# A change to a kernel

A Trainium2 kernel in raw Bass. Each change is traced through the code before it is run; then its result is given, and at the end why.

## The inputs

From the reference program:

~~~python
kernel_name = 'mk_conv_preact_d4_conv_nchw32_r2_b2d618'
~~~

The reference program's inputs, by name, type and shape:

~~~text
x: float32 [4, 32, 256, 256]
L0_conv_weight: float32 [32, 32, 3, 3]
L0_conv_bias: float32 [32]
L1_conv_weights1: float32 [32, 32, 32, 32]
L1_conv_weights2: float32 [32, 32, 32, 32]
L2_conv_conv_w: float32 [32, 32]
L2_conv_conv_b: float32 [32]
L3_conv_conv_w: float32 [1152, 201]
L3_conv_bn_gamma: float32 [1152]
L3_conv_bn_beta: float32 [1152]
L3_conv_bn_mean: float32 [1152]
L3_conv_bn_var: float32 [1152]
~~~

## The kernel

This version passes the check below. Parts that the changes do not touch are left out, as marked.

~~~python
from contextlib import ExitStack
import concourse.bass as bass
from concourse import mybir
ALU = mybir.AluOpType
ACT = mybir.ActivationFunctionType
AX = mybir.AxisListType
F32 = mybir.dt.float32
BF16 = mybir.dt.bfloat16
F32R = mybir.dt.float32r
ds = bass.ds
B, C, H, W = 4, 32, 256, 256
P = 128
HO, WO = H // 2, W // 2
PW = WO + 2
IMG_N = (HO + 2) * PW
MODES = 32
RT = 4
NT = HO // RT
TILE = RT * WO
NPOOL = 5
KW = 52
TAPS3 = 9
FEAT = C * 3
EPS = 1e-5
NCH, CR = 8, 16
CN = CR * WO
L1PE = NT + 8 + 2
# ... lines 28 to 34 stand in the diff
MIX_ROWS = 20
MAXV = 127.0
MAGIC = 12582912.0
MAX_ROWS = [(0, 0), (0, 2), (2, 0), (2, 2), (1, 0), (1, 2), (0, 1), (2, 1), (1, 1)]
CST = {}
_n = 0
# ... lines 41 to 51 left out
def build(nc, x, w0, b0, w2, b2, mixw, w3a, w3b, bn, cst, out):
    with ExitStack() as ctx:
        def sb(name, n, dt=F32):
            return ctx.enter_context(nc.sbuf_tensor(name, [P, n], dt))
        def sem(name):
            return ctx.enter_context(nc.semaphore(name))
        work_at = -(-nc.sbuf_base // 32) * 32
        work = sb("work", ARENA)
        workr = nc.alloc_sbuf_tensor_at("workr", [P, ARENA], F32R, offset=work_at)
        img = sb("img", IMG_N)
        consts = sb("consts", CST_N)
        w0q = sb("w0q", 288, BF16)
        taps0 = sb("taps0", 9 * P, BF16)
# ... lines 65 to 74 stand in the diff
            return grid[:, ds(r, n), c:c + w]
        def tile4(ap):
            return ap.rearrange("p (r w) -> p r w", w=WO)
        def cs(name, p0=0, p1=P):
            return consts[p0:p1, CST[name][0]:CST[name][1]]
        def wk(off, n, p0=0, p1=P):
            return work[p0:p1, off:off + n]
# ... lines 82 to 88 stand in the diff
        amax2, adiag, invs, cscale = col(2), col(2), col(2), col(1)
        a0, o0, ab = col(4), col(4), col(2)
# ... lines 91 to 104 stand in the diff
        w3_lo = [wkr(21280 + 1152 * k, 1152) for k in range(2)]
        q16 = work[:, 0:IMG_N // 2].bitcast(BF16)
        qgrid = q16.rearrange("p (r w) -> p r w", w=PW)
        ybuf = [wk(8450 + 2048 * k, 2048) for k in range(2)]
        tb = [wk(12546 + 512 * k, 512) for k in range(2)]
        xt = wk(0, 16384)
        dft_a = wk(16384, 4096)
        ostack = wk(16384, 4096)
        rrow = wk(20480, 64)
        lrow = wk(20544, 256)
        spec = wk(20800, C * MODES)
        wr = [wk(at, 1024) for at in (21824, 22848, 0, 1024, 16384, 17408, 18432, 19456)]
        mixed = wk(2048, 512)
        mixed2 = wk(21824, 1024)
        gsp = wk(0, 16384).rearrange("p (r m) -> p r m", m=P)
        win = wk(0, 5 * HO)
        p25 = wk(640, 25)
        pg = wk(672, 25)
        filt = wk(700, 25)
        w2s = wk(728, C)
        fdiag = wk(760, 25 * C)
        fbc = wk(1560, 25 * C)
        edge_t = wk(2360, 9 * 25)
        taps2 = wk(2600, 9 * P)
        taps2h, taps2l = wkr(3760, 9 * P), wkr(4912, 9 * P)
        striph = [wkr(6064 + 2 * STRIP * k, STRIP) for k in range(2)]
        stripl = [wkr(6064 + 2 * STRIP * k + STRIP, STRIP) for k in range(2)]
        r_t = [wk(4 * 9 * PW * k, 4 * 9 * PW) for k in range(2)]
        s1_t = wk(9360, 2 * 9 * PW)
        s2_t = wk(11700, 2 * 8 * PW)
        f1_t = wk(13784, 2 * TILE)
# ... lines 136 to 142 stand in the diff
        s_xa = [sem(f"s_xa{k}") for k in range(2)]
# ... lines 144 to 152 stand in the diff
        s_conv0, s_t0, s_x1 = sem("s_conv0"), sem("s_t0"), sem("s_x1")
        s_gnin, s_gnps, s_ve, s_sd, s_rstd = sem("s_gnin"), sem("s_gnps"), sem("s_ve"), sem("s_sd"), sem("s_rstd")
        s_l1pe, s_l1act, s_l1dve = sem("s_l1pe"), sem("s_l1act"), sem("s_l1dve")
        s_row, s_rowps, s_spec = sem("s_row"), sem("s_rowps"), sem("s_spec")
        s_w = [sem(f"s_mixw{k}") for k in range(8)]
        s_prodv, s_prod, s_mix, s_dup, s_ost, s_gz = sem("s_prodv"), sem("s_prod"), sem("s_mix"), sem("s_dup"), sem("s_ost"), sem("s_gz")
        s_inv, s_inva, s_invd, s_y1, s_x2 = sem("s_inv"), sem("s_inva"), sem("s_invd"), sem("s_y1"), sem("s_x2")
        s_pg, s_filt, s_fdiag, s_fsp, s_fbc, s_taps = (sem("s_pg"), sem("s_filt"), sem("s_fdiag"), sem("s_fsp"),
                                                       sem("s_fbc"), sem("s_taps"))
        s_conv2, s_x3, s_edge = sem("s_conv2"), sem("s_x3"), sem("s_edge")
        s_gn3, s_gnd = sem("s_gn3"), sem("s_gnd")
        s_mxp, s_mxr, s_mxz, s_mxd = sem("s_mxp"), sem("s_mxr"), sem("s_mxz"), sem("s_mxd")
        s_striph, s_stripl, s_ones = sem("s_striph"), sem("s_stripl"), sem("s_ones")
        s_inr = [sem(f"s_inr{k}") for k in range(2)]
        s_odd = [sem(f"s_odd{k}") for k in range(2)]
        s_w5, s_parts, s_gn0, s_mxl = sem("s_w5"), sem("s_parts"), sem("s_gn0"), sem("s_mxl")
# ... lines 169 to 175 stand in the diff
            eng.sem_inc(s_held, 1)
        V, A, G, T = nc.vector, nc.scalar, nc.gpsimd, nc.tensor
        sbk = psum[:, SMALL_BANK, :]
        class Chain:
            def __init__(self, eng, s, base):
                self.eng, self.s, self.base, self.n = eng, s, base, 0
            def __call__(self, ins):
                self.n += 1
                ins.then_inc(self.s, 1)
                self.eng.wait_ge(self.s, self.base + self.n)
# ... lines 186 to 191 stand in the diff
            chunks = x.rearrange("b p (i n) -> p b i n", n=4096)
            sp.sem_inc(s_minmax, 2)
            sp.sem_inc(s_sums, 2)
            with sp.Fori(0, B) as b:
                for i in range(4):
# ... lines 197 to 234 stand in the diff
                        hold(sp, s_l1pe, b * L1PE + (NT + 8))
                    if k == 4:
                        hold(sp, s_l1pe, b * L1PE + (NT + 10))
                    sp.dma_start(wr[k], mixw[:, 1024 * k:1024 * k + 1024]).then_inc(s_w[k], 16)
                for n, k in enumerate(WR_DONE):
                    hold(sp, s_mix, b * 16 + (n + 1))
# ... lines 241 to 247 left out
                def load_rows(u8):
                    for jj in range(3):
                        m2, off = (0, 1) if jj == 1 else (1, jj // 2)
                        sp.dma_start(
                            s1_t[32 * jj:32 * jj + 32, :].rearrange("p (q n) -> p q n", q=2)[:, :, 0:9 * PW - 2],
                            byq[:, 2 * m2:2 * m2 + 2, ds(u8 * PW + off, 9 * PW - 2)]).then_inc(s_ins, 16)
                    for i in range(3):
                        m1, off = (0, PW) if i == 1 else (1, PW * (i // 2))
                        sp.dma_start(
                            s2_t[32 * i:32 * i + 32, :].rearrange("p (q n) -> p q n", q=2),
                            byq[:, m1:m1 + 3:2, ds(u8 * PW + off, 8 * PW)]).then_inc(s_ins, 16)
                def load_pixels(u8, k):
                    for n in range(4):
                        sp.dma_start(r_t[k][32 * n:32 * n + 32, :].rearrange("p (q n) -> p q n", q=4),
                                     byq[:, :, ds(u8 * PW, 9 * PW)]).then_inc(s_inr[k], 16)
                def load_maxima(t4, k):
                    sp.dma_start(zh[k][96:96 + 3 * TAPS3, :].bitcast(F32), mx_dram[:, ds(t4 * WO, TILE)]
                                 ).then_inc(s_odd[k], 16)
                def load_next(j, p):
                    u8 = j * (2 * RP) + RP * (p + 1)
                    hold(sp, s_fmax, b * NT + j * 4 + (2 * p + 2))
                    load_rows(u8)
                    hold(sp, s_pd, b * (9 * NT) + j * 36 + (18 * p + 18))
                    load_pixels(u8, (p + 1) % 2)
                    for k in range(2):
                        hold(sp, s_y3, b * (9 * NT) + j * 36 + (18 * p + 9 * k + 9))
                        load_maxima(u8 + RT * k, k)
                for e in range(NCH):
                    sp.wait_ge(s_gn3, b * NCH + (e + 1))
                    r0 = 0 if e == 0 else 1 + CR * e
                    r1 = HO + 2 if e == NCH - 1 else 1 + CR * (e + 1)
                    sp.dma_start(gn_dram[:, r0 * PW:r1 * PW], img[:, r0 * PW:r1 * PW]
                                 ).then_inc(s_gn0 if e == 0 else s_gnd, 16)
# ... lines 281 to 287 stand in the diff
                for n, (i, jj) in enumerate(MAX_ROWS):
                    q, r0, c0 = 2 * (jj != 1) + (i != 1), int(i == 0), int(jj == 0)
# ... lines 290 to 295 stand in the diff
                    load_maxima(RT * k, k)
                hold(sp, s_gnd, b * (16 * (NCH - 1)) + 16 * (NCH - 1))
                with sp.Fori(0, NPAIR // 2 - 1) as j:
# ... lines 299 to 313 stand in the diff
            pe.wait_ge(s_amax, 1)
# ... lines 315 to 321 stand in the diff
            with pe.Fori(0, B) as b:
                with pe.Fori(0, NCH) as e:
                    for v in range(4):
                        if v == 0:
                            pe.wait_ge(s_q, b * (NCH + 1) + e + 1)
                        if v == 3:
# ... lines 328 to 334 stand in the diff
                group_stats(b, 0)
                pe.wait_ge(s_x1, b * NT + (NT + 2))
                pe.wait_ge(s_w5, 16 * 14)
                for g in range(NT):
                    if g >= 4:
                        pe.wait_ge((s_l1act, s_l1dve)[g % 2], b * 20 + (g // 2 - 1))
                    for r in range(RT):
                        mm = T.transpose(bank(2 + g % 4)[:, P * r:P * r + P], image_row(RT * g + r + 1), cs("ident"))
                    mm.then_inc(s_l1pe, 1)
                dw = cs("dftw").rearrange("p (m f) -> p m f", m=2)
                for g in range(8):
# ... lines 346 to 351 left out
                    for c in range(8):
                        for m2 in range(2):
                            at = (64 * m2 + 32 * m1 + c0 + c) * HO
                            mm = T.matmul(bank(2 + g % 4)[:, 64 * c:64 * c + 64], xt[:, at:at + HO], dw[:, m2, :],
                                          start=(m2 == 0), stop=(m2 == 1))
                    mm.then_inc(s_l1pe, 1)
# ... lines 358 to 365 left out
                for h in range(2):
                    for m1 in range(2):
                        for s in range(2):
                            mm = T.matmul(bank(2 + h), hc[:, m1, s, :], av[:, m1, 16 * h:16 * h + 16, s, :],
                                          start=(m1 + s == 0), stop=(m1 + s == 2))
                    mm.then_inc(s_l1pe, 1)
                for g in range(16):
# ... lines 373 to 377 left out
                    for o in range(2):
                        at = P * (2 * g + o)
                        mm = T.matmul(bank(2 + g % 4)[:, 256 * o:256 * o + 256], ostack[:, at:at + P], cs("idfth"),
                                      start=True, stop=True)
                    mm.then_inc(s_inv, 1)
                pe.wait_ge(s_inva, b * 16 + 16)
                pe.wait_ge(s_invd, b * 16 + 16)
                for g in range(NT):
                    if g >= 4:
                        pe.wait_ge(s_x2, b * NT + (g - 3))
                    for r in range(RT):
                        mm = T.matmul(bank(2 + g % 4)[:, P * r:P * r + P], gsp[:, RT * g + r, :], cs("idftw"),
                                      start=True, stop=True)
                    mm.then_inc(s_y1, 1)
# ... lines 392 to 394 left out
                T.matmul(sbk[:, 32:33], w2r[:, :], pb, start=True, stop=True).then_inc(s_filt, 1)
                pe.wait_ge(s_fdiag, b + 1)
                for h in range(2):
                    mm = T.matmul(bank(4 + h)[:, 0:400], ones_row[0:C, :], fdiag[0:C, 400 * h:400 * h + 400],
                                  start=True, stop=True)
                mm.then_inc(s_fsp, 1)
                hold(pe, s_taps, b + 1)
                with pe.Fori(0, NT // 4) as j:
                    for v in range(4):
# ... lines 404 to 407 left out
                        hi, lo = (t[v // 2].rearrange("p (r w) -> p r w", w=PW) for t in (striph, stripl))
                        for s in range(9):
                            r0, c0 = (v % 2) * RT + s // 3, s % 3
                            for n, (wt, img_part) in enumerate(((taps2h, hi), (taps2h, lo), (taps2l, hi))):
                                mm = T.matmul(bank(2 + v), wt[:, P * s:P * s + P],
                                              img_part[:, r0:r0 + RT, c0:c0 + WO],
                                              start=(s + n == 0), stop=(s + n == 10))
                        mm.then_inc(s_conv2, 1)
                group_stats(b, 2)
                for g in range(NT):
                    if g % 4 == 0:
                        pe.wait_ge(s_gn3, b * NCH + (g // 4 + 1))
                    if g >= 4:
                        pe.wait_ge(s_mxr, b * NT + (g - 3))
                    for r in range(RT):
                        mm = T.transpose(bank(2 + g % 4)[:, P * r:P * r + P], image_row(RT * g + r + 1), cs("ident"))
                    mm.then_inc(s_mxp, 1)
                pe.wait_ge(s_mxr, b * NT + NT)
                for q in range(4):
                    mm = T.transpose(bank(0)[:, P * q:P * q + P], mxt[:, P * q:P * q + P], cs("ident"))
                mm.then_inc(s_mxp, 1)
                with pe.Fori(0, NT // 2) as j:
                    for k in range(2):
# ... lines 431 to 433 left out
                        for n in range(9):
                            m = 9 * k + n
                            pe.wait_ge(s_pd, b * (9 * NT) + j * 18 + (m + 13))
                            for i, (ft, kr) in enumerate(((xh, P), (xh, P), (xl, P), (yl, P), (zh, 125))):
                                mm = T.matmul(bank(m % 6), w5[i][0:kr, P * n:P * n + P], ft[k][0:kr, :],
                                              start=(i == 0), stop=(i == 4))
# ... lines 440 to 445 stand in the diff
                for i in range(4):
                    act.wait_ge(s_xa[i % 2], b * 32 + (16 * (i // 2) + 16))
                    act.wait_ge(s_ident, b * 4 + (i + 1))
                    A.activation(junk[0], xa[i % 2], ACT.Identity, accum_out=sm[:, ds(b * 4 + i, 1)]).then_inc(s_ident, 1)
                    act.wait_ge(s_sums, b * 4 + (i + 2))
# ... lines 451 to 474 stand in the diff
                        act.wait_ge(s_l1pe, b * L1PE + j * 4 + (2 * k + 1))
                        A.copy(xt.rearrange("p (m r) -> p m r", r=HO)[:, :, ds(j * (4 * RT) + 2 * RT * k, RT)],
                               psum[:, 2 + 2 * k, :].rearrange("p (r m) -> p m r", r=RT)).then_inc(s_l1act, 1)
                for g in range(0, 8, 2):
                    act.wait_ge(s_l1pe, b * L1PE + (NT + g + 1))
                    A.copy(dft_a[:, 512 * g:512 * g + 512], psum[:, 2 + g % 4, :]).then_inc(s_l1act, 1)
                def clear(r0, r1, half):
                    p0 = 64 * half
                    A.copy(gsp[p0:p0 + 64, r0:r1, 64 - p0:128 - p0],
                           zero[p0:p0 + 64, :].unsqueeze(1).to_broadcast([64, r1 - r0, 64])).then_inc(s_gz, 1)
                act.wait_ge(s_l1pe, b * L1PE + (NT + 8))
                clear(MIX_ROWS, HO, 0)
                clear(MIX_ROWS, HO, 1)
# ... lines 488 to 491 left out
                for g in range(16):
                    act.wait_ge(s_inv, b * 16 + (g + 1))
                    A.copy(gsp[0:64, :, 0:64].rearrange("p r (m o) -> p o m r", m=2)[:, 2 * g:2 * g + 2, :, :],
                           psum[0:64, 2 + g % 4, :].rearrange("p (o m r) -> p o m r", o=2, m=2)).then_inc(s_inva, 1)
                root(b, 1)
                act.wait_ge(s_fsp, b + 1)
                for h in range(2):
                    A.copy(fbc[:, 400 * h:400 * h + 400], psum[:, 4 + h, 0:400]).then_inc(s_fbc, 1)
                def strip_high(r, k):
                    A.copy(striph[k], img[:, ds(r * PW, STRIP)]).then_inc(s_striph, 1)
                strip_high(0, 0)
                strip_high(RP, 1)
                with act.Fori(0, NT // 4 - 1) as j:
# ... lines 505 to 507 left out
                root(b, 2)
                act.wait_ge(s_rstd, b + 1)
                for e in range(NCH):
                    A.activation(rows(1 + CR * e, CR), rows(1 + CR * e, CR), ACT.Identity, bias=nmr, scale=rstd
                                 ).then_inc(s_gn3, 1)
                act.wait_ge(s_mxp, b * (NT + 1) + (NT + 1))
                A.copy(mz[:, 0:512], psum[:, 0, :]).then_inc(s_mxz, 1)
                A.copy(mz[:, 1024:1536], psum[:, 0, :]).then_inc(s_mxz, 1)
                def high(j, k, free=True):
                    if free:
                        act.wait_ge(s_y3, b * (9 * NT) + j * 18 + (9 * k - 9))
                    act.wait_ge(s_fmax, b * NT + j * 2 + 2)
                    at = slice(TILE * k, TILE * k + TILE)
# ... lines 521 to 556 stand in the diff
                    for k in range(8):
# ... lines 558 to 579 stand in the diff
                    V.tensor_reduce(mx[:, ds(b * 4 + i, 1)], xa[i % 2], AX.X, ALU.max)
                    V.tensor_reduce(mn[:, ds(b * 4 + i, 1)], xa[i % 2], AX.X, ALU.min).then_inc(s_minmax, 1)
            v.wait_ge(s_minmax, 2 + 16)
            v.wait_ge(s_sums, 2 + 16)
            v.wait_ge(s_const, 16 * 7)
# ... lines 585 to 596 stand in the diff
            pre(V.tensor_reduce(st8[:, 4:8], by_batch(sq), AX.X, ALU.add))
            V.tensor_scalar(st8, st8, 1.0 / (HO * WO), None, ALU.mult).then_inc(s_mom0, 1)
            v.wait_ge(s_mom0ps, 1)
            pre(V.tensor_copy(mu0, sbk[:, 0:4]))
            pre(V.tensor_tensor(ve0, mu0, mu0, ALU.mult))
            pre(V.tensor_tensor(ve0, sbk[:, 4:8], ve0, ALU.subtract))
            V.tensor_scalar(ve0, ve0, 0.0, EPS, ALU.max, ALU.add).then_inc(s_var0, 1)
            v.wait_ge(s_root0, 1)
            rsqrt(pre, rs0, ve0, sd0, a0)
            pre(V.tensor_tensor(tmp4, tmp4, mu0, ALU.subtract))
            pre(V.tensor_tensor(tmp5, mu0, tmp5, ALU.subtract))
            pre(V.tensor_tensor(tmp4, tmp4, tmp5, ALU.max))
            pre(V.tensor_tensor(tmp4, tmp4, rs0, ALU.mult))
            pre(V.tensor_reduce(amax2[:, 0:1], tmp4, AX.X, ALU.max))
            V.tensor_reduce(amax2[:, 1:2], w0f, AX.X, ALU.max, apply_absolute_value=True).then_inc(s_amax, 1)
            v.wait_ge(s_amaxps, 1)
            pre(V.tensor_reduce(tmp1[0:2, :], sbk[0:2, 128:256], AX.X, ALU.max))
# ... lines 614 to 621 left out
            pre(V.tensor_tensor(o0, mu0, a0, ALU.mult))
            pre(V.tensor_scalar(o0, o0, -1.0, None, ALU.mult))
            pre(V.tensor_scalar(w0f, w0f, invs[:, 1:2], MAXV, ALU.mult, ALU.min))
            pre(V.tensor_scalar(w0f, w0f, -MAXV, MAGIC, ALU.max, ALU.add))
            pre(V.tensor_scalar(w0q[:, :], w0f, MAGIC, None, ALU.subtract))
            def place_taps(taps, radius, one):
                ts = taps.rearrange("p (dy dx n o) -> p dy dx n o", dy=3, dx=3, n=4)
                for m2 in range(2):
                    for m1 in range(2):
                        for n2 in range(2):
                            for n1 in range(2):
                                dy, ky, ny = shifts(radius, m1, n1)
                                dx, kx, nx = shifts(radius, m2, n2)
                                p0 = 64 * m2 + 32 * m1
                                last = one(ts[p0:p0 + 32, dy + 1:dy + 1 + ny, dx + 1:dx + 1 + nx, 2 * n2 + n1, :],
                                           p0, ky, ny, kx, nx)
                return last
# ... lines 639 to 658 stand in the diff
            v.wait_ge(s_parts, 1)
            v.wait_ge(s_mx0, 16)
            with v.Fori(0, B) as b:
                link = Chain(v, s_link, b * LINKS)
                def group_norm(g):
                    link(V.bn_aggr(mv, bnst[:, :]))
                    link(V.tensor_tensor(tmp1, mv[:, 0:1], mv[:, 0:1], ALU.mult))
                    V.tensor_tensor(mv[:, 1:2], mv[:, 1:2], tmp1, ALU.add).then_inc(s_gnin, 1)
# ... lines 667 to 669 left out
                    link(V.tensor_tensor(ve, mom[:, 1:2], tmp1, ALU.subtract))
                    V.tensor_scalar(ve, ve, 0.0, EPS, ALU.max, ALU.add).then_inc(s_ve, 1)
                    v.wait_ge(s_sd, b * 3 + (g + 1))
                    rsqrt(link, rstd, ve, sd, tmp1)
                def stats(r, t):
                    link_n = bnst[:, ds(t * 6, 6)] if not isinstance(t, int) else bnst[:, 6 * t:6 * t + 6]
                    return V.bn_stats(link_n, rows(r, RT))
                V.tensor_copy(ab[:, 0:1], a0[:, ds(b, 1)])
# ... lines 678 to 697 stand in the diff
                link(V.tensor_tensor(tmp1, mom[:, 0:1], rstd, ALU.mult))
                link(V.tensor_scalar(lrow[0:C, 0:128], ones_row[0:C, :], rstd[0:C, :], None, ALU.mult))
                V.tensor_scalar(lrow[0:C, 128:256], cs("dcmask", 0, C), tmp1[0:C, :], None, ALU.mult).then_inc(s_row, 1)
                with v.Fori(0, NT // 4) as j:
                    for k in range(2):
                        v.wait_ge(s_l1pe, b * L1PE + j * 4 + (2 * k + 2))
                        V.tensor_copy(xt.rearrange("p (m r) -> p m r", r=HO)[:, :, ds(j * (4 * RT) + (2 * RT * k + RT), RT)],
                                      psum[:, 3 + 2 * k, :].rearrange("p (r m) -> p m r", r=RT)).then_inc(s_l1dve, 1)
                for g in range(1, 8, 2):
                    v.wait_ge(s_l1pe, b * L1PE + (NT + g + 1))
                    V.tensor_copy(dft_a[:, 512 * g:512 * g + 512], psum[:, 2 + g % 4, :]).then_inc(s_l1dve, 1)
# ... lines 709 to 716 left out
                V.tensor_tensor(sp3[:, :, 0], sp3[:, :, 0], rrow[:, C:2 * C], ALU.subtract).then_inc(s_spec, 1)
# ... lines 718 to 744 left out
                with v.Fori(0, NT // 4) as j:
                    for k in range(4):
                        r = rows(j * (4 * RT) + (k * RT + 1), RT)
                        v.wait_ge(s_y1, b * NT + j * 4 + (k + 1))
                        V.tensor_tensor(r, tile4(psum[:, 2 + k, :]), r, ALU.add).then_inc(s_x2, 1)
                        v.wait_ge(s_x2, b * NT + j * 4 + (k + 1))
                        V.bn_stats(bnst[:, ds(j * 24 + 6 * k, 6)], r).then_inc(s_link, 1)
# ... lines 752 to 775 left out
                V.tensor_scalar(pg, p25, pa, pb, ALU.mult, ALU.subtract).then_inc(s_pg, 1)
# ... lines 777 to 795 left out
                V.tensor_tensor(taps2l, taps2, taps2h.bitcast(F32), ALU.subtract).then_inc(s_taps, 1)
                def add_conv2(t, v4, fix=None):
                    r0 = t * RT + 1
                    r = rows(r0, RT)
                    v.wait_ge(s_conv2, b * NT + t + 1)
                    V.scalar_tensor_tensor(out=r, in0=tile4(psum[:, 2 + v4, :]), scalar=be[:, 0:1], in1=r,
                                           op0=ALU.add, op1=ALU.add).then_inc(s_x3, 1)
# ... lines 803 to 814 left out
                    V.bn_stats(at, r).then_inc(s_link, 1)
# ... lines 816 to 853 left out
                def maxima(j, p, step):
# ... lines 855 to 862 left out
                    if step == 2:
                        v.wait_ge(s_half, base + 1)
                        V.tensor_tensor(f1, f1, s1[0:FEAT, 1, 1:RP + 1, 0:WO], ALU.max).then_inc(s_fmax, 1)
                    if step == 3:
                        v.wait_ge(s_half, base + 2)
                        V.tensor_tensor(f2, f2, s2[0:FEAT, 1, :, 1:WO + 1], ALU.max).then_inc(s_fmax, 1)
                def low(j, p, k, f):
                    low_, high_, src = ((xl, xh, f1_t), (yl, zh, f2_t))[f]
                    v.wait_ge(s_hi, b * (5 * NT) + j * 20 + (10 * p + 5 * k + f + 1))
                    V.tensor_tensor(low_[k][0:FEAT, :], src[0:FEAT, TILE * k:TILE * k + TILE],
                                    high_[k][0:FEAT, :].bitcast(F32), ALU.subtract).then_inc(s_lo, 1)
                def pair(j, p, more=True):
                    rv = r_t[p].rearrange("p (q r w) -> p q r w", q=4, w=PW)
                    v.wait_ge(s_inr[p], b * (32 * NPAIR) + j * 64 + 64)
                    for m in range(18):
# ... lines 878 to 882 left out
                        if n6 == 0:
                            v.wait_ge(s_two, b * NT + j * 4 + (2 * p + k6 + 1))
                        else:
                            v.wait_ge(s_acc, b * (8 * NT) + j * 32 + (16 * p + 8 * k6 + n6 + 8))
                        V.scalar_tensor_tensor(
                            out=tile4(pd_t[m % 6]), in0=tile4(psum[:, m % 6, :]), scalar=0.0,
                            in1=rv[:, q, y0:y0 + RT, x0:x0 + WO], op0=ALU.max, op1=ALU.mult).then_inc(s_pd, 1)
                        if n == 2:
                            v.wait_ge(s_pd, b * (9 * NT) + j * 36 + (18 * p + 9 * k + 20))
                            two = pd_t[(9 * k + 1) % 6]
                            V.tensor_tensor(two, pd_t[(9 * k) % 6], two, ALU.add).then_inc(s_two, 1)
# ... lines 894 to 905 left out
                V.tensor_tensor(mz[:, 512:1024], psum[:, 0, :], mz[:, 0:512].bitcast(F32), ALU.subtract
                                ).then_inc(s_mxl, 1)
                maxima(0, 0, 2)
                maxima(0, 0, 3)
                for f in range(2):
                    low(0, 0, 0, f)
                with v.Fori(0, NPAIR // 2 - 1) as j:
                    pair(j, 0)
# ... lines 914 to 920 stand in the diff
    t = np.zeros((P, CST_N), np.float64)
    def put(name, a):
        t[0:a.shape[0], CST[name][0]:CST[name][1]] = a
    p = np.arange(P)
    put("ident", np.eye(P))
# ... lines 926 to 968 left out
def kernel(x, L0_conv_weight, L0_conv_bias, L1_conv_weights1, L1_conv_weights2, L2_conv_conv_w, L2_conv_conv_b,
# ... lines 970 to 987 left out
    bn = columns(np.stack([np.asarray(L3_conv_bn_gamma), np.asarray(L3_conv_bn_beta),
# ... lines 989 to 1001 left out
~~~

## The check

Each version is built for the chip and then run in the instruction-level simulator with its race detector on. The run must end, and the outputs must be finite and agree with the reference within bounds. A version can fail by a data race, a semaphore race, a deadlock, NaN or inf, wrong values, a read of memory that it has not written, or a refusal by the build. The simulator fills memory that was never written with NaN and refuses most reads of bytes that still belong to an earlier tile. The race detector takes semaphore waits and drains, with what follows from them, as order. Queue order serves between TensorE's matmuls and transposes, except in the row-tile case below; on another engine it does not order a compute instruction's write after an earlier compute instruction's read, whatever the distance. It also counts as data races, when nothing orders them, two engines on one PSUM bank and 32-partition quadrant, reads included; two matmuls from different row tiles of one tiling mode into one bank and quadrant; and two Pool instructions in which different Q7 cores both read or both write the same 16 partitions, the cores being counted from each operand's start partition. A wait on an engine's compute instruction covers its earlier compute instructions. Most reads of SBUF or PSUM bytes last written under another tensor's name are refused, padding included.

## Change 1, to the kernel above

~~~diff
--- before.py
+++ after.py
@@ -28,7 +28,7 @@
 NPAIR = NT // 2
 RP = 2 * RT
 STRIP = (RP + 2) * PW
-ARENA = 24064
+ARENA = 25088
 LINKS = 152
 WR_DONE = (1, 0, 4, 6, 2, 3, 5, 7)
 WR_DVE = (1, 4, 6)
@@ -65,10 +65,11 @@
         w2r = sb("w2r", P)
         w5 = [sb(f"w5_{n}", 9 * P, F32R) for n in range(5)]
         bnst = sb("bnst", NT * 6)
-        small = sb("small", 160)
+        small = sb("small", 240)
         psum = ctx.enter_context(nc.psum_tensor("psum", [P, 8, 512], F32))
         SMALL_BANK = 6
         gn_dram = nc.dram_tensor("gn_dram", (P, IMG_N), F32, kind="Internal").ap()
+        bn_dram = nc.dram_tensor("bn_dram", (2, 9 * P), F32, kind="Internal").ap()
         mx_dram = nc.dram_tensor("mx_dram", (3 * TAPS3, HO * WO), F32, kind="Internal").ap()
         grid = img[:, :].rearrange("p (r w) -> p r w", w=PW)
         def rows(r, n, c=1, w=WO):
@@ -82,7 +83,7 @@
         used = [0]
         def col(n=1):
             used[0] += n
-            assert used[0] <= 160
+            assert used[0] <= 240
             return small[:, used[0] - n:used[0]]
         mx, mn, sm, sq = col(16), col(16), col(16), col(16)
         st8, mu0, rs0, ve0, sd0, tmp4, tmp5 = col(8), col(4), col(4), col(4), col(4), col(4), col(4)
@@ -91,14 +92,15 @@
         mv, mom, ve, sd, rstd, tmp1, nmr, std = col(2), col(2), col(1), col(1), col(1), col(1), col(1), col(1)
         pa, pb, bp, b0c, b2c = col(1), col(1), col(1), col(1), col(1)
         be = col(9)
+        bnc, bnsc = col(4 * TAPS3), col(2 * TAPS3)
+        bnv, bnr, bnt = col(TAPS3), col(TAPS3), col(TAPS3)
         ones_row = sb("ones_row", P)
         zero = sb("zero", 64)
         def wkr(off, n):
             return workr[:, off:off + n]
         xa = [wk(4096 * k, 4096) for k in range(2)]
         junk = [wk(8192 + 2048 * k, 2048).bitcast(BF16) for k in range(2)]
-        bnrow = [wk(1152 * k, 1152) for k in range(8)]
-        zrow = wk(9216, 3 * 1152)
+        scale_row = wk(12288, 1152)
         w3_raw = [wk(16384 + 1152 * k, 1152) for k in range(2)]
         w0f = wk(18688, 288)
         w3_hi = [wkr(18976 + 1152 * k, 1152) for k in range(2)]
@@ -136,7 +138,7 @@
         f2_t = wk(14808, 2 * TILE)
         xh, xl, yl, zh = ([wkr(15832 + TILE * (4 * k + n), TILE) for k in range(2)] for n in range(4))
         pd_t = [wk(19928 + 512 * k, 512) for k in range(6)]
-        acc_t = [wk(23000 + 512 * k, 512) for k in range(2)]
+        acc_t = [wk(23000 + 512 * k, 512) for k in range(4)]
         mxt = wk(19928, 512)
         mz = wkr(20440, 3 * 512)
         s_const, s_fill = sem("s_const"), sem("s_fill")
@@ -144,9 +146,9 @@
         s_minmax, s_sums = sem("s_minmax"), sem("s_sums")
         s_mom0, s_mom0ps, s_var0, s_root0 = sem("s_mom0"), sem("s_mom0ps"), sem("s_var0"), sem("s_root0")
         s_amax, s_amaxps, s_adiag, s_adps = sem("s_amax"), sem("s_amaxps"), sem("s_adiag"), sem("s_adps")
-        s_bnrow, s_bnvar, s_bnroot, s_w3, s_biasrow = (sem("s_bnrow"), sem("s_bnvar"), sem("s_bnroot"),
-                                                       sem("s_w3"), sem("s_biasrow"))
-        s_zero, s_mx0 = sem("s_zero"), sem("s_mx0")
+        s_bnc, s_bnvar, s_bnroot, s_bnsc, s_bnd, s_bnrow, s_w3 = (
+            sem("s_bnc"), sem("s_bnvar"), sem("s_bnroot"), sem("s_bnsc"), sem("s_bnd"), sem("s_bnrow"), sem("s_w3"))
+        s_mx0 = sem("s_mx0")
         s_pre, s_link = sem("s_pre"), sem("s_link")
         s_x = [sem(f"s_chunk{e}") for e in range(NCH)]
         s_ab, s_y, s_clip, s_q = sem("s_ab"), sem("s_y"), sem("s_clip"), sem("s_q")
@@ -169,7 +171,7 @@
         s_ins, s_half, s_fmax, s_hi, s_lo, s_two = (sem("s_ins"), sem("s_half"), sem("s_fmax"),
                                                            sem("s_hi"), sem("s_lo"), sem("s_two"))
         s_y3, s_pd, s_acc = sem("s_y3"), sem("s_pd"), sem("s_acc")
-        s_out = [sem(f"s_out{k}") for k in range(2)]
+        s_out = [sem(f"s_out{k}") for k in range(4)]
         s_held, s_res, s_ident = sem("s_held"), sem("s_res"), sem("s_ident")
         def hold(eng, s, value):
             eng.wait_ge(s, value)
@@ -186,6 +188,8 @@
         block = ctx.enter_context(nc.Block())
         @block.sync
         def _(sp):
+            sp.dma_start(bnc.rearrange("p (r n) -> p r n", n=TAPS3), bn.rearrange("r (p n) -> p r n", n=TAPS3)
+                         ).then_inc(s_bnc, 16)
             for dst, src in ((consts[:, :], cst), (w0f, w0), (b0c, b0), (w2r[:, :], w2), (b2c, b2),
                              (w3_raw[0][0:FEAT + TAPS3, :], w3a), (w3_raw[1][0:FEAT, :], w3b)):
                 sp.dma_start(dst, src).then_inc(s_const, 16)
@@ -197,38 +201,18 @@
                     sp.wait_ge(s_minmax, b * 4 + (i + 1))
                     sp.wait_ge(s_sums, b * 4 + (i + 1))
                     sp.dma_start(xa[i % 2], x[b, :, 4096 * i:4096 * (i + 1)]).then_inc(s_xa[i % 2], 16)
-            sp.wait_ge(s_minmax, 2 + 16)
-            sp.wait_ge(s_sums, 2 + 16)
-            for r in range(4):
-                sp.dma_start(bnrow[r], bn[r:r + 1, :].to_broadcast([P, 9 * P])).then_inc(s_bnrow, 16)
-            sp.wait_ge(s_zero, 1)
-            sp.dma_start(mx_dram.rearrange("a n -> (a n)").rearrange("(p n) -> p n", p=P), zrow).then_inc(s_mx0, 16)
-            sp.wait_ge(s_w3, 1)
-            sp.dma_start(w3_raw[0][105:106, :], bnrow[5][96:97, :]).then_inc(s_biasrow, 16)
+            sp.wait_ge(s_fill, 5)
+            sp.dma_start(mx_dram.rearrange("a n -> (a n)").rearrange("(p n) -> p n", p=P),
+                         img[:, 0:3 * TAPS3 * HO]).then_inc(s_mx0, 16)
             sp.wait_ge(s_mx0, 16)
-            def assemble():
-                hi, lo = w3_hi, w3_lo
-                for n, p0, src, r0, r1 in (
-                        (0, 0, hi[0], 0, 96), (0, 96, hi[1], 0, 32),
-                        (1, 0, lo[0], 0, 96), (1, 96, lo[1], 0, 32),
-                        (2, 0, hi[0], 0, 96), (2, 96, lo[1], 32, 64),
-                        (3, 0, hi[1], 0, 96), (3, 96, lo[1], 64, 96),
-                        (4, 32, hi[1], 32, 96),
-                        (4, 96, hi[0], 96, 105), (4, 105, hi[0], 96, 105),
-                        (4, 114, lo[0], 96, 105),
-                        (4, 123, hi[0], 105, 106), (4, 124, lo[0], 105, 106)):
-                    sp.dma_start(w5[n][p0:p0 + r1 - r0, :].bitcast(F32), src[r0:r1, :].bitcast(F32)
-                                 ).then_inc(s_w5, 16)
-            sp.wait_ge(s_parts, 1)
-            assemble()
             with sp.Fori(0, B) as b:
                 for e in range(NCH):
                     sp.wait_ge(s_res, b * NT + (4 * e + 4))
                     sp.dma_start(rows(1 + CR * e, CR),
                                  x[b, :, CN * e:CN * (e + 1)].rearrange("p (r w) -> p r w", w=WO)
                                  ).then_inc(s_x[e], 16)
-                for k in range(2):
-                    hold(sp, s_out[k], b * (8 * NT) + 1)
+                for k in range(4):
+                    hold(sp, s_out[k], b * (4 * NT) + 1)
                 sp.wait_ge(s_w5, 16 * 14)
                 for k in range(8):
                     if k == 2:
@@ -281,7 +265,6 @@
                     if e == 3:
                         hold(sp, s_gn0, b * 16 + 16)
                         load_rows(0)
-                load_pixels(0, 0)
                 hold(sp, s_mxz, b * 2 + 2)
                 sp.wait_ge(s_mxl, b + 1)
                 planes = mx_dram.rearrange("(v n) (r w) -> n r v w", n=TAPS3, w=WO)
@@ -290,6 +273,7 @@
                     sp.dma_start(planes[n, r0:HO, :, c0:WO],
                                  mz.bitcast(F32).rearrange("p (v q w) -> p v q w", v=3, q=4)[0:HO - r0, :, q, 0:WO - c0]
                                  ).then_inc(s_mxd, 16)
+                load_pixels(0, 0)
                 hold(sp, s_ones, b * 2 + 2)
                 hold(sp, s_mxd, b * (16 * TAPS3) + 16 * TAPS3)
                 for k in range(2):
@@ -299,15 +283,15 @@
                     load_next(j, 0)
                     load_next(j, 1)
                 load_next(NPAIR // 2 - 1, 0)
-            for k in range(2):
-                sp.wait_ge(s_out[k], B * 8 * NT + 1)
+            for k in range(4):
+                sp.wait_ge(s_out[k], B * 4 * NT + 1)
         @block.tensor
         def _(pe):
             def bank(n):
                 return psum[:, n, :]
             def image_row(r):
                 return img[:, r * PW + 1:r * PW + 1 + WO]
-            pe.sem_inc(s_t0, 2)
+            pe.sem_inc(s_t0, 4)
             pe.wait_ge(s_const, 16 * 7)
             pe.wait_ge(s_mom0, 1)
             T.matmul(sbk[:, 0:8], cs("group"), st8, start=True, stop=True).then_inc(s_mom0ps, 1)
@@ -315,7 +299,6 @@
             T.transpose(sbk[0:2, 128:256], amax2, cs("ident")).then_inc(s_amaxps, 1)
             pe.wait_ge(s_adiag, 1)
             T.matmul(sbk[:, 256:258], ones_row[0:2, :], adiag[0:2, :], start=True, stop=True).then_inc(s_adps, 1)
-            pe.wait_ge(s_biasrow, 16)
             def group_stats(b, g):
                 pe.wait_ge(s_gnin, b * 3 + (g + 1))
                 T.matmul(sbk[:, 0:2], cs("group"), mv, start=True, stop=True).then_inc(s_gnps, 1)
@@ -328,7 +311,7 @@
                             pe.wait_ge(s_q, b * (NCH + 1) + e + 2)
                         pe.wait_ge(s_t0, b * NT + e * 4 + (v + 1))
                         for s in range(9):
-                            mm = T.matmul(bank(v % 2), taps0[:, P * s:P * s + P],
+                            mm = T.matmul(bank(v), taps0[:, P * s:P * s + P],
                                           qgrid[:, ds(e * CR + (v * RT + s // 3), RT), s % 3:s % 3 + WO],
                                           start=(s == 0), stop=(s == 8))
                         mm.then_inc(s_conv0, 1)
@@ -440,6 +423,8 @@
                             mm.then_inc(s_y3, 1)
         @block.scalar
         def _(act):
+            act.wait_ge(s_bnvar, 1)
+            A.activation(bnr, bnv, ACT.Sqrt).then_inc(s_bnroot, 1)
             act.sem_inc(s_ident, 1)
             act.sem_inc(s_res, NT)
             with act.Fori(0, B) as b:
@@ -451,24 +436,26 @@
                     A.activation(junk[1], xa[i % 2], ACT.Square, accum_out=sq[:, ds(b * 4 + i, 1)]).then_inc(s_sums, 1)
             act.wait_ge(s_var0, 1)
             A.activation(sd0, ve0, ACT.Sqrt).then_inc(s_root0, 1)
-            act.wait_ge(s_bnvar, 1)
-            A.activation(bnrow[4], bnrow[3], ACT.Sqrt).then_inc(s_bnroot, 1)
             def root(b, g):
                 act.wait_ge(s_ve, b * 3 + (g + 1))
                 A.activation(sd, ve, ACT.Sqrt).then_inc(s_sd, 1)
             with act.Fori(0, B) as b:
                 act.wait_ge(s_ab, b + 1)
-                for e in range(NCH):
+                def to_grid(e):
                     act.wait_ge(s_x[e], b * 16 + 16)
                     if e >= 2:
                         act.wait_ge(s_q, b * (NCH + 1) + (e - 1))
-                    A.activation(ybuf[e % 2].rearrange("p (r w) -> p r w", w=WO), rows(1 + CR * e, CR), ACT.Identity,
+                    A.activation(tile4(ybuf[e % 2]), rows(1 + CR * e, CR), ACT.Identity,
                                  bias=ab[:, 1:2], scale=ab[:, 0:1]).then_inc(s_y, 1)
-                with act.Fori(0, NT // 2) as j:
-                    for k in range(2):
-                        act.wait_ge(s_conv0, b * NT + j * 2 + (k + 1))
-                        act.wait_ge(s_x1, b * NT + j * 2 + (k + 1))
-                        A.activation(tb[k], psum[:, k, :], ACT.Identity, bias=b0c, scale=cscale).then_inc(s_t0, 1)
+                for e in range(3):
+                    to_grid(e)
+                for e in range(NCH):
+                    for v in range(4):
+                        act.wait_ge(s_conv0, b * NT + (4 * e + v + 1))
+                        act.wait_ge(s_x1, b * NT + (4 * e + v + 1))
+                        A.activation(tb[v % 2], psum[:, v, :], ACT.Identity, bias=b0c, scale=cscale).then_inc(s_t0, 1)
+                    if e + 3 < NCH:
+                        to_grid(e + 3)
                 root(b, 0)
                 with act.Fori(0, NT // 4) as j:
                     for k in range(2):
@@ -521,36 +508,60 @@
                     for dst, p0, src, r0, r1 in ((xh, 0, f1_t, 0, 96), (zh, 0, f2_t, 0, 96), (xh, 96, f2_t, 0, 32),
                                                  (xl, 96, f2_t, 32, 64), (yl, 96, f2_t, 64, 96)):
                         A.copy(dst[k][p0:p0 + r1 - r0, :], src[r0:r1, at]).then_inc(s_hi, 1)
-                def restore(j, k):
-                    act.wait_ge(s_out[k], b * (8 * NT) + j * 16 + 1)
-                    A.activation(tile4(acc_t[k]), rows(j * (2 * RT) + (k * RT + 1), RT),
+                def restore(j, v):
+                    act.wait_ge(s_out[v % 4], b * (4 * NT) + j * 16 + (16 * (v // 4) + 1))
+                    A.activation(tile4(acc_t[v % 4]), rows(j * (4 * RT) + (v * RT + 1), RT),
                                  ACT.Identity, bias=mom[:, 0:1], scale=std).then_inc(s_res, 1)
-                def store(j, k):
-                    act.wait_ge(s_acc, b * (8 * NT) + j * 16 + (8 * k + 16))
-                    act.dma_start(out[b, :, ds(j * (2 * TILE) + k * TILE, TILE)], acc_t[k]).then_inc(s_out[k], 16)
+                def store(j, v):
+                    act.wait_ge(s_acc, b * (8 * NT) + j * 32 + (8 * v + 16))
+                    act.dma_start(out[b, :, ds(j * (4 * TILE) + v * TILE, TILE)], acc_t[v % 4]).then_inc(s_out[v % 4], 16)
                 for k in range(2):
                     high(0, k, free=False)
                     restore(0, k)
-                with act.Fori(0, NT // 2 - 1) as j:
-                    for k in range(2):
-                        high(j + 1, k)
-                        store(j, k)
-                        restore(j + 1, k)
-                store(NT // 2 - 1, 0)
-                store(NT // 2 - 1, 1)
+                with act.Fori(0, NT // 4 - 1) as j:
+                    for v in range(4):
+                        high(j * 2 + (v // 2 + 1), v % 2)
+                        restore(j, v + 2)
+                        store(j, v)
+                for v in range(2):
+                    high(NT // 2 - 1, v)
+                    restore(NT // 4 - 1, v + 2)
+                    store(NT // 4 - 1, v)
         @block.gpsimd
         def _(pool):
             pool.sem_inc(s_acc, 8)
-            pool.sem_inc(s_out[0], 1)
-            pool.sem_inc(s_out[1], 1)
+            for k in range(4):
+                pool.sem_inc(s_out[k], 1)
             G.memset(ones_row[:, :], 1.0).then_inc(s_fill, 1)
             G.memset(zero[:, :], 0.0).then_inc(s_fill, 1)
             G.memset(w5[4][0:32, :].bitcast(F32), 0.0).then_inc(s_fill, 1)
             G.memset(taps0[:, :], 0.0).then_inc(s_fill, 1)
+            pool.wait_ge(s_bnsc, 1)
+            pool.dma_start(bn_dram.rearrange("r (p n) -> p r n", n=TAPS3), bnsc.rearrange("p (r n) -> p r n", n=TAPS3)
+                           ).then_inc(s_bnd, 16)
             G.memset(img[:, :], 0.0).then_inc(s_fill, 1)
-            pool.wait_ge(s_minmax, 2 + 16)
-            pool.wait_ge(s_sums, 2 + 16)
-            G.memset(zrow, 0.0).then_inc(s_zero, 1)
+            pool.wait_ge(s_bnd, 16)
+            pool.dma_start(scale_row, bn_dram[0:1, :].to_broadcast([P, 9 * P])).then_inc(s_bnrow, 16)
+            pool.dma_start(w3_raw[0][105:106, :], bn_dram[1:2, :]).then_inc(s_bnrow, 16)
+            pool.wait_ge(s_const, 16 * 7)
+            pool.wait_ge(s_bnrow, 32)
+            for f, kr in ((0, FEAT + TAPS3), (1, FEAT)):
+                G.tensor_tensor(w3_raw[f][0:kr, :], w3_raw[f][0:kr, :], scale_row[0:kr, :], ALU.mult).then_inc(s_w3, 1)
+            def assemble():
+                hi, lo = w3_hi, w3_lo
+                for n, p0, src, r0, r1 in (
+                        (0, 0, hi[0], 0, 96), (0, 96, hi[1], 0, 32),
+                        (1, 0, lo[0], 0, 96), (1, 96, lo[1], 0, 32),
+                        (2, 0, hi[0], 0, 96), (2, 96, lo[1], 32, 64),
+                        (3, 0, hi[1], 0, 96), (3, 96, lo[1], 64, 96),
+                        (4, 32, hi[1], 32, 96),
+                        (4, 96, hi[0], 96, 105), (4, 105, hi[0], 96, 105),
+                        (4, 114, lo[0], 96, 105),
+                        (4, 123, hi[0], 105, 106), (4, 124, lo[0], 105, 106)):
+                    pool.dma_start(w5[n][p0:p0 + r1 - r0, :].bitcast(F32), src[r0:r1, :].bitcast(F32)
+                                 ).then_inc(s_w5, 16)
+            pool.wait_ge(s_parts, 1)
+            assemble()
             with pool.Fori(0, B) as b:
                 hold(pool, s_spec, b + 1)
                 with pool.Fori(0, 2) as j:
@@ -558,22 +569,42 @@
                         if k not in WR_DVE:
                             pool.wait_ge(s_w[k], b * 32 + j * 16 + 16)
                             G.tensor_tensor(wr[k], wr[k], spec, ALU.mult).then_inc(s_prod, 1)
-                with pool.Fori(0, NT // 2) as j:
-                    for k in range(2):
+                with pool.Fori(0, NT // 4) as j:
+                    for v in range(4):
                         for n in range(1, 9):
                             if n == 1:
-                                pool.wait_ge(s_two, b * NT + j * 2 + (k + 1))
-                                pool.wait_ge(s_res, b * NT + j * 2 + (NT + k + 1))
+                                pool.wait_ge(s_two, b * NT + j * 4 + (v + 1))
+                                pool.wait_ge(s_res, b * NT + j * 4 + (NT + v + 1))
                             else:
-                                pool.wait_ge(s_pd, b * (9 * NT) + j * 18 + (9 * k + n + 19))
-                                pool.wait_ge(s_acc, b * (8 * NT) + j * 16 + (8 * k + n + 7))
-                            G.tensor_tensor(acc_t[k], acc_t[k], pd_t[(9 * k + n) % 6], ALU.add).then_inc(s_acc, 1)
+                                pool.wait_ge(s_pd, b * (9 * NT) + j * 36 + (9 * v + n + 19))
+                                pool.wait_ge(s_acc, b * (8 * NT) + j * 32 + (8 * v + n + 7))
+                            G.tensor_tensor(acc_t[v], acc_t[v], pd_t[(9 * v + n) % 6], ALU.add).then_inc(s_acc, 1)
+                for v in (2, 3):
+                    pool.wait_ge(s_acc, b * (8 * NT) + (8 * NT - 16 + 8 * v))
+                    pool.dma_start(out[b, :, (NT - 4 + v) * TILE:(NT - 3 + v) * TILE], acc_t[v]).then_inc(s_out[v], 16)
         @block.vector
         def _(v):
             pre = Chain(v, s_pre, 0)
             v.sem_inc(s_pd, 18)
             v.sem_inc(s_x3, 4)
             v.sem_inc(s_x1, 2)
+            def rsqrt(link, r, var, root, t):
+                link(V.reciprocal(r, root))
+                link(V.tensor_tensor(t, r, r, ALU.mult))
+                link(V.tensor_tensor(t, t, var, ALU.mult))
+                link(V.tensor_scalar(t, t, -0.5, 1.5, ALU.mult, ALU.add))
+                link(V.tensor_tensor(r, r, t, ALU.mult))
+            v.wait_ge(s_bnc, 16)
+            gamma, beta, mean, var = (bnc[:, TAPS3 * r:TAPS3 * r + TAPS3] for r in range(4))
+            scale, bias = bnsc[:, 0:TAPS3], bnsc[:, TAPS3:2 * TAPS3]
+            V.tensor_scalar(bnv, var, EPS, None, ALU.add).then_inc(s_bnvar, 1)
+            v.wait_ge(s_bnroot, 1)
+            rsqrt(pre, scale, bnv, bnr, bnt)
+            pre(V.tensor_tensor(scale, scale, gamma, ALU.mult))
+            pre(V.tensor_scalar(scale, scale, 1.0 / TAPS3, None, ALU.mult))
+            pre(V.tensor_tensor(bnt, mean, scale, ALU.mult))
+            V.scalar_tensor_tensor(out=bias, in0=beta, scalar=1.0 / TAPS3, in1=bnt,
+                                   op0=ALU.mult, op1=ALU.subtract).then_inc(s_bnsc, 1)
             with v.Fori(0, B) as b:
                 for i in range(4):
                     v.wait_ge(s_xa[i % 2], b * 32 + (16 * (i // 2) + 16))
@@ -585,12 +616,6 @@
             v.wait_ge(s_fill, 5)
             def by_batch(ap):
                 return ap.rearrange("p (b i) -> p b i", i=4)
-            def rsqrt(link, r, var, root, t):
-                link(V.reciprocal(r, root))
-                link(V.tensor_tensor(t, r, r, ALU.mult))
-                link(V.tensor_tensor(t, t, var, ALU.mult))
-                link(V.tensor_scalar(t, t, -0.5, 1.5, ALU.mult, ALU.add))
-                link(V.tensor_tensor(r, r, t, ALU.mult))
             pre(V.tensor_reduce(tmp4, by_batch(mx), AX.X, ALU.max))
             pre(V.tensor_reduce(tmp5, by_batch(mn), AX.X, ALU.min))
             pre(V.tensor_reduce(st8[:, 0:4], by_batch(sm), AX.X, ALU.add))
@@ -639,20 +664,9 @@
             wq = w0q[:, :].rearrange("p (ky kx o) -> p ky kx o", ky=3, kx=3)
             pre(place_taps(taps0[:, :], 1, lambda dst, p0, ky, ny, kx, nx: V.tensor_copy(
                 dst, wq[p0:p0 + 32, ky:ky + 2 * ny - 1:2, kx:kx + 2 * nx - 1:2, :])))
-            v.wait_ge(s_bnrow, 64)
-            V.tensor_scalar(bnrow[3], bnrow[3], EPS, None, ALU.add).then_inc(s_bnvar, 1)
-            v.wait_ge(s_bnroot, 1)
-            rsqrt(pre, bnrow[6], bnrow[3], bnrow[4], bnrow[7])
-            pre(V.tensor_tensor(bnrow[6], bnrow[6], bnrow[0], ALU.mult))
-            pre(V.tensor_scalar(bnrow[6], bnrow[6], 1.0 / TAPS3, None, ALU.mult))
-            n = FEAT + TAPS3
-            pre(V.tensor_tensor(w3_raw[0][0:n, :], w3_raw[0][0:n, :], bnrow[6][0:n, :], ALU.mult))
-            pre(V.tensor_tensor(w3_raw[1][0:FEAT, :], w3_raw[1][0:FEAT, :], bnrow[6][0:FEAT, :], ALU.mult))
-            pre(V.tensor_tensor(bnrow[7], bnrow[2], bnrow[6], ALU.mult))
-            V.scalar_tensor_tensor(out=bnrow[5], in0=bnrow[1], scalar=1.0 / TAPS3, in1=bnrow[7],
-                                   op0=ALU.mult, op1=ALU.subtract).then_inc(s_w3, 1)
-            v.wait_ge(s_biasrow, 16)
-            for f, kr in ((0, n + 1), (1, FEAT)):
+            v.wait_ge(s_w3, 2)
+            v.wait_ge(s_bnrow, 32)
+            for f, kr in ((0, FEAT + TAPS3 + 1), (1, FEAT)):
                 pre(V.tensor_copy(w3_hi[f][0:kr, :], w3_raw[f][0:kr, :]))
                 ins = V.tensor_tensor(w3_lo[f][0:kr, :], w3_raw[f][0:kr, :], w3_hi[f][0:kr, :].bitcast(F32), ALU.subtract)
             ins.then_inc(s_parts, 1)
@@ -678,20 +692,26 @@
                 V.tensor_copy(ab[:, 1:2], o0[:, ds(b, 1)]).then_inc(s_ab, 1)
                 V.memset(qgrid[:, 0:HO + 2:HO + 1, :], 0.0)
                 V.memset(qgrid[:, 1:HO + 1, 0:PW:PW - 1], 0.0)
-                for e in range(NCH):
+                def quantise(e):
                     v.wait_ge(s_y, b * NCH + (e + 1))
                     V.tensor_scalar(ybuf[e % 2], ybuf[e % 2], MAXV, -MAXV, ALU.min, ALU.max).then_inc(s_clip, 1)
                     v.wait_ge(s_clip, b * NCH + (e + 1))
                     V.tensor_scalar(qgrid[:, 1 + CR * e:1 + CR * (e + 1), 1:WO + 1], tile4(ybuf[e % 2]),
                                     MAGIC, MAGIC, ALU.add, ALU.subtract).then_inc(s_q, 1)
-                v.sem_inc(s_q, 1)
-                with v.Fori(0, NT // 2) as j:
-                    for k in range(2):
-                        r = rows(j * (2 * RT) + (k * RT + 1), RT)
-                        v.wait_ge(s_t0, b * NT + j * 2 + (k + 3))
-                        V.tensor_tensor(r, tile4(tb[k]), r, ALU.add).then_inc(s_x1, 1)
-                        v.wait_ge(s_x1, b * NT + j * 2 + (k + 3))
-                        V.bn_stats(bnst[:, ds(j * 12 + 6 * k, 6)], r).then_inc(s_link, 1)
+                for e in range(3):
+                    quantise(e)
+                for e in range(NCH):
+                    for n in range(4 * e, 4 * e + 4):
+                        r = rows(n * RT + 1, RT)
+                        v.wait_ge(s_t0, b * NT + (n + 5))
+                        V.tensor_tensor(r, tile4(tb[n % 2]), r, ALU.add).then_inc(s_x1, 1)
+                        v.wait_ge(s_x1, b * NT + (n + 3))
+                        V.bn_stats(bnst[:, 6 * n:6 * n + 6], r).then_inc(s_link, 1)
+                    if e + 3 < NCH:
+                        quantise(e + 3)
+                        if e + 3 == NCH - 1:
+                            v.sem_inc(s_q, 1)
+                hold(v, s_acc, b * (8 * NT) + 8)
                 link.n += NT
                 hold(v, s_link, link.base + link.n)
                 group_norm(0)
@@ -914,7 +934,6 @@
                     pair(j, 1)
                 pair(NPAIR // 2 - 1, 0)
                 pair(NPAIR // 2 - 1, 1, more=False)
-                hold(v, s_acc, b * (8 * NT) + (8 * NT + 8))
                 assert link.n == LINKS, link.n
 def _tables():
     import numpy as np
~~~

### Trace

1. Hunks in order.
- ARENA goes from 24064 to 25088 and `small` from 160 to 240. `bn_dram`, `bnc`, `bnsc`, `bnv`, `bnr`, `bnt` and `scale_row` are new.
- `acc_t` goes from 2 slots to 4, and `s_out` likewise. Semaphores are renamed.
- SP: the `bnc` load is added, `mx_dram` is zeroed from `img`, `assemble` leaves, the `s_out` counts change and `load_pixels(0, 0)` moves.
- PE: `s_t0` starts at 4, conv0 uses `bank(v)` (0 to 3), and the bias-row wait goes.
- ACT: early Sqrt, interleaved `to_grid`, four-slot `restore`/`store`.
- Pool: batch-norm DMAs, the w3 multiply, `assemble`, four accumulators and the last two stores.
- DVE: batch-norm on [P, 9], interleaved `quantise`; `hold(v, s_acc, ...)` moves from the batch's end to just before `group_norm(0)`.

2. Space. Here NT=32, TILE=512, PW=130, IMG_N=16900. `acc_t[3]` ends at 23000+2048=25048, under 25088. The new columns are 36+18+27=81, against 80 added to `small`; with the earlier `col` calls, 137, they make 218, under 240. Printed bytes: work 100352, img 67600, w5 23040, bnst 768, small 960, w0q 576, taps0 2304, and w2r, ones_row and zero 1280, which make 196880. CST_N is left out, so the total against about 212992 cannot be formed; growth is 4416 bytes.

3. Batch-norm path. `bnc` is loaded on `s_bnc`; DVE waits 16. `bnv` goes through `s_bnvar` to the ACT Sqrt and back by `s_bnroot`. The `pre` chain orders `scale`; the last write raises `s_bnsc`. Pool waits for that, writes `bn_dram`, and waits `s_bnd` 16 before reading it back. The two readers share `s_bnrow`, and 32 is both in full. `scale_row` at 12288 starts where `junk[1]` ends (8192+4096). The row 105 DMA and the multiply on rows 0 to 104 are disjoint. DVE waits `s_w3` 2 and `s_bnrow` 32. Pool's elementwise operands are SBUF only. This closes.

4. `mx_dram`: 27*16384/128=3456 columns, which is `img[:, 0:3456]`, written by the fifth fill; SP waits `s_fill` 5. SP also waits `s_mx0` 16 before loading x into `img`. Closed. `assemble` on Pool waits `s_parts`; PE and SP still wait `s_w5` 16*14.

5. Conv0 counts. Tile n on bank n%4 waits `s_t0` n+1; with 4 at the start, that is ACT's copy of tile n-4. DVE's tile n waits n+5, ACT's own copy n. ACT's write to `tb[n%2]` waits `s_x1` n+1, which with 2 initially is tile n-2 added. Can the interleaving lock? `to_grid(2)` waits `s_q` 1, from `quantise(0)`; PE at e=2, v=3 waits `s_q` 4, from `quantise(3)`, which DVE issues after tiles 0 to 3; ACT issues `to_grid(3)` after the same tiles. At e=7, v=3 the wait for 9 is met by the extra increment. No cycle.

6. Accumulator slots. ACT restores tiles 0 and 1, then in trip j tiles 4j+2 to 4j+5, then 30 and 31: 2+28+2=32. `restore(j, 4)` waits `s_out[0]` at 16j+17, and `store(j, 0)` was issued two steps earlier. `restore(j, 2)` waits 16j+1, tile 4j-2's store, issued in trip j-1. `store` of tile t waits 8t+16, exactly its eighth add. Pool's last waits are 256 for tile 30 and 264 for 31, both correct. Each slot stores 8 times, 128=4*NT per batch. Closed.

7. The moved hold. Before, DVE ended each batch with `hold(v, s_acc, b * (8 * NT) + (8 * NT + 8))`. Now the next batch starts with two `ab` copies, then `V.memset(qgrid[:, 0:HO + 2:HO + 1, :], 0.0)` and `V.memset(qgrid[:, 1:HO + 1, 0:PW:PW - 1], 0.0)`, and only much later `hold(v, s_acc, b * (8 * NT) + 8)`. What does `qgrid` share? It is work columns 0 to 8449; `r_t[1]` is 4680 to 9359, read by `pair(15, 1)` as `in1=rv[...]` until the batch's last product. DVE's queue does not order a write after an earlier read under the check, so a wait must.

8. Which of the last pair's reads has DVE waited for? At n=2, k=1 (m=11) it waits `s_pd` at 18p+9k+20, past the initial 18 that is 11 products of the pair, m up to 10. The `s_acc` wait of m=17 is for the add of product 11; Pool's wait for n=2 is 9v+21, covering products through m=11. Any wait for PE's matmul m=17 goes no further: PE itself waits `s_pd` at m+13=30, twelve products. So m=12 to 17 stay unwaited. With `more=False` no next pair follows; part of `pair` is left out, but no printed line waits for these products.

9. Do the bytes meet? A `qgrid` row is 65 fp32 columns; the second memset touches fp32 columns 65r and 65r+64 for r=1 to 128. `r_t[1]` begins at 72*65, a plane is 18*65 and a row 2*65, so those are x=0, 64, 65 and 129 of each covered row. Every product reads 128 neighbouring x from an `r_t` plane of width 130, hence x=64 and 65. Planes q=0 to 2 end at column 8190, wholly inside `qgrid`. The last six products are six taps; one plane of a stride-2 split serves at most four taps of a 3x3 window, so some use q below 3. The overlap is real.

10. Could a wait sit between? The printed batch start has none: `link = Chain(...)` issues nothing and neither `ab` copy waits; the second only increments. The `s_ab` increment orders ACT, not DVE against itself. The Trainium skill's VectorE page describes the drain after an op as a start-to-start gap and not a data-visibility fence, so it gives no order here. The first DVE wait is `v.wait_ge(s_y, ...)` inside `quantise`, after both memsets. The quantised writes are safe, since `s_y` follows `s_ab`; the memsets are not.

11. Other users of the moved hold: `dft_a` over `pd_t`, and writes of `mom`, come after the moved hold, so they remain covered. `ybuf` and `tb` lie below 13570 and follow `s_ab`. SP's `wr` loads wait all four `s_out`. `load_pixels(0, 0)` only moves later. These close.

12. Weighing: counts and slots hold. The fault is the border memset at b=1 against the previous batch's last `r_t[1]` reads on the same engine, left unordered by the moved hold; the race detector meets it on every schedule. A left-out wait in `pair`, or a drain in the loop, would be the only rescue. The forecast is a data race.

Verdict before the run: it fails with a data race (chance of passing: 27 in 100).

### Result

The version failed with a data race.

~~~text
RaceCondition: Single-core race (core 0)
WRITE(work) without proper synchronization with prior op READ(workr_49) that updates s_w5 to 112, but this WRITE only waited on s_w5 >= 0. The prior op is SDMA packets on SWDGE queue 0 (qPoolDynamic) engines 0,1,2,3,4,5,6,7,8,9,10,11,12,13,14,15 (#9 on engine 0).
Prior Instruction I-2835 :  PL DMACopy out=[dt.float32@w5_3_set:[[1152, 96], [1, 1152]]] in=[dt.float32@workr_49_set+20128:[[25088, 96], [1, 1152]]] queue=qPoolDynamic mode=Copy oob_is_err=True cce_op=AluOpType.bypass single_packet=False ant_dge_precooked=False  update:S[s_w5]+=16
Current Instruction I-3677 : DVE TensorScalarPtr wait:S[s_link]>=R[DVE_tmp_3674] out=[dt.float32@work_set+20544:[[25088, 32], [1, 128]]] in=[dt.float32@ones_row_set:[[128, 32], [1, 128]], dt.float32@small_set+119:[[240, 32], [1, 1]]] op0=AluOpType.mult reverse0=False op1=AluOpType.bypass reverse1=False apply_transpose=False is_tensor_scalar_addr=False is_scalar_tensor_tensor=False is_tensor_tensor_scan=False negate_second_output=False  update:S[s_link]++1
~~~

## Trying a fix

The message sets the `DVE` write of `lrow`, work columns 20544 to 20671, against a Pool DMA reading `w3_hi[1]`, columns 20128 to 21279, into `w5[3]`. That read raises `s_w5` to 112; DVE waited for 0. In batch 0, `lrow` is written after `group_norm(0)`, before DVE waits on `s_l1pe`, whose producer has waited `s_w5`. Formerly `assemble()` sat on SP ahead of the x loads, so within each ring their writes followed its reads, and `s_x` carried that order to DVE. Moving `assemble` to Pool broke this. DVE must wait for all 14 copies, 224, before `lrow`; returning `assemble` to SP would undo the change. Trace steps 7 to 10 name a separate slip, mended too: the `qgrid` memsets need a wait on the previous batch's products, `s_pd` at 18 plus 9*NT per batch.

~~~diff
--- before.py
+++ after.py
@@ -691,4 +691,5 @@
                 V.tensor_copy(ab[:, 0:1], a0[:, ds(b, 1)])
                 V.tensor_copy(ab[:, 1:2], o0[:, ds(b, 1)]).then_inc(s_ab, 1)
+                hold(v, s_pd, b * (9 * NT) + 18)
                 V.memset(qgrid[:, 0:HO + 2:HO + 1, :], 0.0)
                 V.memset(qgrid[:, 1:HO + 1, 0:PW:PW - 1], 0.0)
@@ -717,4 +718,5 @@
                 group_norm(0)
                 link(V.tensor_tensor(tmp1, mom[:, 0:1], rstd, ALU.mult))
+                v.wait_ge(s_w5, 16 * 14)
                 link(V.tensor_scalar(lrow[0:C, 0:128], ones_row[0:C, :], rstd[0:C, :], None, ALU.mult))
                 V.tensor_scalar(lrow[0:C, 128:256], cs("dcmask", 0, C), tmp1[0:C, :], None, ALU.mult).then_inc(s_row, 1)
~~~

The wait for 224 covers every `assemble` read before `lrow`; Pool issues those copies after `s_parts`, which DVE raises before the batches, so no cycle arises. The `s_pd` count is 18 at batch 0 and includes all earlier products later, so it cannot lock, while the late `s_acc` hold stays. No space or `link` count changes. The remaining risk is a third fault in left-out lines or in the new Pool stores; passing is more likely than not. Chance of passing: 77 in 100.

The patched version stopped with an error in the simulator.

~~~text
RuntimeError: Attempt to update semaphore #206 s_out2 in software dma but it must start at 0 and instead its value is 113
~~~

### A second try, on top of the first

The first fault is gone: the run got past its place, and another one now shows. Pool's store of tile 30 in batch 0 goes out as a software DMA that increments `s_out[2]`, which holds 113: one from `pool.sem_inc(s_out[k], 1)` and 7*16 from ACT's stores of tiles 2 to 26. The Trainium skill's DMA page asks for a dedicated semaphore, at 0 at its first DMA use. The change's last Pool lines, storing tiles 30 and 31 on `s_out[v]`, break that; `s_out[3]` has the same slip. Those stores need a semaphore of their own, `s_tail`, rising 32 a batch; slots 2 and 3 then gain 112, not 128, in SP's waits and in `restore`. Storing from ACT would tie it to the last adds again. `s_bnd`, `s_bnrow` and `s_w5` start at 0.

~~~diff
--- before.py
+++ after.py
@@ -173,4 +173,5 @@
         s_y3, s_pd, s_acc = sem("s_y3"), sem("s_pd"), sem("s_acc")
         s_out = [sem(f"s_out{k}") for k in range(4)]
+        s_tail = sem("s_tail")
         s_held, s_res, s_ident = sem("s_held"), sem("s_res"), sem("s_ident")
         def hold(eng, s, value):
@@ -213,5 +214,6 @@
                                  ).then_inc(s_x[e], 16)
                 for k in range(4):
-                    hold(sp, s_out[k], b * (4 * NT) + 1)
+                    hold(sp, s_out[k], b * (4 * NT - 16 * (k // 2)) + 1)
+                hold(sp, s_tail, b * 32)
                 sp.wait_ge(s_w5, 16 * 14)
                 for k in range(8):
@@ -285,5 +287,6 @@
                 load_next(NPAIR // 2 - 1, 0)
             for k in range(4):
-                sp.wait_ge(s_out[k], B * 4 * NT + 1)
+                sp.wait_ge(s_out[k], B * (4 * NT - 16 * (k // 2)) + 1)
+            sp.wait_ge(s_tail, B * 32)
         @block.tensor
         def _(pe):
@@ -510,5 +513,5 @@
                         A.copy(dst[k][p0:p0 + r1 - r0, :], src[r0:r1, at]).then_inc(s_hi, 1)
                 def restore(j, v):
-                    act.wait_ge(s_out[v % 4], b * (4 * NT) + j * 16 + (16 * (v // 4) + 1))
+                    act.wait_ge(s_out[v % 4], b * (4 * NT - 16 * (v % 4 // 2)) + j * 16 + (16 * (v // 4) + 1))
                     A.activation(tile4(acc_t[v % 4]), rows(j * (4 * RT) + (v * RT + 1), RT),
                                  ACT.Identity, bias=mom[:, 0:1], scale=std).then_inc(s_res, 1)
@@ -517,4 +520,5 @@
                     act.dma_start(out[b, :, ds(j * (4 * TILE) + v * TILE, TILE)], acc_t[v % 4]).then_inc(s_out[v % 4], 16)
                 for k in range(2):
+                    act.wait_ge(s_tail, b * 32)
                     high(0, k, free=False)
                     restore(0, k)
@@ -582,5 +586,5 @@
                 for v in (2, 3):
                     pool.wait_ge(s_acc, b * (8 * NT) + (8 * NT - 16 + 8 * v))
-                    pool.dma_start(out[b, :, (NT - 4 + v) * TILE:(NT - 3 + v) * TILE], acc_t[v]).then_inc(s_out[v], 16)
+                    pool.dma_start(out[b, :, (NT - 4 + v) * TILE:(NT - 3 + v) * TILE], acc_t[v]).then_inc(s_tail, 16)
         @block.vector
         def _(v):
~~~

`s_tail` starts at 0 and only Pool's DMAs raise it. SP and ACT wait for both stores of every earlier batch, 32 each, before the slots are reused, and a batch's own tail stores follow those waits through `s_res` and `s_acc`. Slots 2 and 3 see seven ACT stores, so `restore` at j=7 waits 113, which is reached. Risks are one more semaphore, and later batches the simulator has not yet shown clean. Chance of passing: 80 in 100.

The patched version passed the check.

The run confirms both repairs together, in the simulator, not on a chip. They cure both reported faults and keep Pool's tail stores. Neither the `s_pd` hold nor the new waits on `s_tail` was tested alone, and the race behind the hold rests partly on left-out lines of `pair`. ACT's `s_tail` wait stands earlier than slot reuse needs: tiles 0 and 1 use slots 0 and 1.

## Why change 1 failed

An engine that overwrites a DMA's source bytes needs order after that DMA's reads. By the DMA page of the Trainium skill, the full completion semaphore gives it. In the first kernel the x loads followed `assemble` ring by ring, and `s_x` and `s_y` carried the order.

The second rule is the one that the second message states: a semaphore that a software DMA updates must start at 0. In the first kernel the only DMAs that raised `s_out` were from ACT's queue.

A chip has no order in the first case either, so a late read would put `lrow` values into `w5[3]`. All of conv0 stands between, so a strike is unlikely; not run.

The trace in hindsight. The outcome was reached by a wrong cause. Step 4 decided the miss: "PE and SP still wait `s_w5`" is true, but it never asked who overwrites the DMA sources, and DVE had no such wait.

Step 12's "the race detector meets it on every schedule" is not borne out: the first run ended in batch 0, before the memset of b=1.

Step 6's "Closed" holds for the counts, but it did not ask which queue first raises `s_out[2]` and `s_out[3]` from a software DMA, and at what value. Its "issued in trip j-1" fails at j=0: in a later batch the Pool store of tile 30 serves. Step 7's `pair(15, 1)` misnames the call: NPAIR is 16, so the last one, `pair(NPAIR // 2 - 1, 1, more=False)`, is `pair(7, 1)`.

The memset race of steps 7 to 10 recounts well (m=12 to 17 unwaited), but rests partly on left-out lines of `pair`; no run shows it. The patched version waits for all 288 products of each earlier batch before the memsets.

To carry over. When DMAs move to another engine's queue, list every later writer of their source bytes and find what orders each after those reads, such as a wait, direct or through other waits, on their completion semaphore, since order once carried by later DMAs on the old queue can be lost. Then check that a semaphore raised by software DMAs is at 0 when the first of them raises it.
